# A change to a kernel

A Trainium2 kernel in Tile for eight cores. Each change is traced through the code before it is run; then its result is given, and at the end why.

## The inputs

From the reference program:

~~~python
kernel_name = 'mk_flamingo_gated_d1_seqx_r4_e39b7e'
~~~

The reference program's inputs, by name, type and shape, before any split over the cores:

~~~text
x: bfloat16 [8, 512, 256]
ctx_1024: bfloat16 [8, 1601, 256]
g_xattn: bfloat16 [1]
g_ffn: bfloat16 [1]
L0_xattn_Wq: bfloat16 [256, 256]
L0_xattn_Wk: bfloat16 [256, 256]
L0_xattn_Wv: bfloat16 [256, 256]
L0_xattn_Wo: bfloat16 [256, 256]
L0_ffn_router_w: bfloat16 [8, 256]
L0_ffn_w1: bfloat16 [8, 256, 1024]
L0_ffn_w2: bfloat16 [8, 1024, 256]
~~~

## The kernel

This version passes the check below. Parts that the changes do not touch are left out, as marked.

~~~python
import concourse.bass as bass
import concourse.tile as tile
from concourse import mybir
from concourse.libnrt import PhysicalAddress, get_dma_mask_from_physical, logical_to_physical_core_id
F32 = mybir.dt.float32
BF = mybir.dt.bfloat16
U32 = mybir.dt.uint32
I16 = mybir.dt.int16
AF = mybir.ActivationFunctionType
ALU = mybir.AluOpType
AX = mybir.AxisListType
PSUM = bass.MemoryType.PSUM
B, N, C, L = 8, 512, 256, 1601
H, DH = 16, 16
# ... lines 15 to 18 left out
LT = 13
LTAIL = L - 12 * 128
EPS = 1e-5
def input_shard_spec():
    core = ("core_a", "core_b", "hbm")
    return {"x": (core, None, None), "ctx_1024": (core, None, None)}
def kernel(tc, ins, outs):
# ... lines 26 to 30 left out
    with st:
        sb = st.enter_context(tc.tile_pool(name="sb", bufs=1))
        sm = st.enter_context(tc.tile_pool(name="sm", bufs=4))
        psS = st.enter_context(tc.tile_pool(name="psS", bufs=3, space=PSUM))
        psA = st.enter_context(tc.tile_pool(name="psA", bufs=1, space=PSUM))
        ph1 = contextlib.ExitStack()
        ap = ph1.enter_context(tc.tile_pool(name="ap", bufs=1))
        ep = ph1.enter_context(tc.tile_pool(name="ep", bufs=9))
# ... lines 39 to 43 left out
            return psS.tile([128, 1024], F32, name=name, tag="S")
# ... lines 45 to 47 left out
        for nm in ("Wq", "Wk", "Wv", "Wo"):
            wraw[nm] = ap.tile([128, 2, C], BF, name="raw" + nm)
        ctx_sb = ap.tile([128, LT, C], BF, name="ctx_sb")
# ... lines 51 to 57 left out
        load_w("Wk", 0, 1)
        load_ctx(0, 0, 2)
        load_w("Wq", 0, 1)
        load_ctx(0, 2, 4)
        load_w("Wv", 0, 2)
        load_ctx(1, 0, 4)
        load_ctx(2, 0, 4)
        nc.sync.dma_start(out=ctx_sb[:LTAIL, 12, :], in_=ctx[0, 1536:L, :])
        load_w("Wq", 1, 2)
        load_w("Wk", 1, 2)
        load_w("Wo", 0, 2)
        g_sb = sb.tile([128, 2], BF, name="g_sb")
        nc.sync.dma_start(out=g_sb[:, 0:1], in_=ins["g_xattn"][None, :].broadcast_to([128, 1]))
        nc.sync.dma_start(out=g_sb[:, 1:2], in_=ins["g_ffn"][None, :].broadcast_to([128, 1]))
# ... lines 72 to 88 left out
        nc.scalar.activation(warm[:], warm[:], AF.Exp)
# ... lines 90 to 94 left out
        nc.vector.tensor_copy(pidx[:], pid_i[:])
        iot = sb.tile([128, CAP], BF, name="iot")
        nc.vector.tensor_copy(iot[:], iot_i[:])
        ident = sb.tile([128, 128], BF, name="ident")
        nc.vector.tensor_scalar(ident[:], iot[:, :128], pidx[:], None, op0=ALU.is_equal)
        hm = sb.tile([128, 4], F32, name="hm")
        nc.vector.tensor_reduce(hm[:], ident[:].rearrange("p (m w c) -> p w m c", m=2, c=16), op=ALU.add, axis=AX.XY)
        hm8 = sb.tile([128, 8], F32, name="hm8")
        nc.vector.tensor_reduce(hm8[:], ident[:].rearrange("p (h c) -> p h c", c=16), op=ALU.add, axis=AX.X)
        mhalf = sb.tile([128, 4], F32, name="mhalf")
        nc.vector.memset(mhalf[:], -0.5)
        eul = sb.tile([128, 4], F32, name="eul")
# ... lines 107 to 113 stand in the diff
        iots = sb.tile([128, 2 * CAP - 128], BF, name="iots")
        iotp, iotr = iots[:, CAP - 128:], iots[:, 0:CAP]
        nc.gpsimd.tensor_scalar_add(iots[:, 0:CAP - 128], iot_i[:, 128:CAP], 1.0)
        nc.gpsimd.tensor_scalar_add(iots[:, CAP - 128:], iot_i[:], 1.0)
        wT = {nm: sb.tile([128, 2, 256], BF, name="T" + nm) for nm in ("Wq", "Wk", "Wv", "Wo")}
        ctxT = [ap.tile([128, LT * 128], BF, name=f"ctxT{c}") for c in range(2)]
        kT = [ap.tile([128, LT * 128], BF, name=f"kT{c}") for c in range(2)]
        xnT = [ap.tile([128, N], BF, name=f"xnT{c}") for c in range(2)]
        qm = [[ap.tile([128, N], BF, name=f"qm{c}{w}") for w in range(4)] for c in range(2)]
        qraw = [ap.tile([128, N], BF, name=f"qraw{c}") for c in range(2)]
        rows = [128] * 12 + [LTAIL]
        vcopy, acopy = nc.vector.tensor_copy, nc.scalar.copy
        def wtrans(nm, a0, a1, copy, scale=None):
            w = (a1 - a0) * 128
            p = wtile([128, 2, w], BF, "wTp")
            for a in range(a0, a1):
                for d in range(2):
                    nc.tensor.transpose(p[:, d, (a - a0) * 128:(a - a0 + 1) * 128],
                                        wraw[nm][:, a, d * 128:(d + 1) * 128], ident[:])
            if scale is None:
                return lambda: copy(wT[nm][:, :, a0 * 128:a1 * 128], p[:])
            return lambda: nc.vector.tensor_scalar_mul(wT[nm][:, :, a0 * 128:a1 * 128], p[:], scale)
        def groups(g):
            ts = list(range(4 * g, min(4 * g + 4, LT)))
            return ts, sum(rows[t] for t in ts)
        def ctx_transpose(g, copy):
            ts, tot = groups(g)
            p = wtile([128, 2, 512], BF, "cTp")
            for i, t in enumerate(ts):
                for c in range(2):
                    nc.tensor.transpose(p[:, c, i * 128:i * 128 + rows[t]],
                                        ctx_sb[:rows[t], t, c * 128:(c + 1) * 128], ident[:rows[t], :rows[t]])
            def out():
                for c in range(2):
                    copy(ctxT[c][:, 512 * g:512 * g + tot], p[:, c, :tot])
            return out
        def k_proj(g, c, copy, p=None, halves=False):
            ts, tot = groups(g)
            if p is None:
                p = wtile([128, 512], F32, "kp")
# ... lines 154 to 165 stand in the diff
                        nc.tensor.matmul(p[:rows[t], i].rearrange("p a b -> p (a b)"), ctxT[d][:, t * 128:t * 128 + rows[t]],
                                         wT["Wv"][:, d, c * 128:(c + 1) * 128], start=(d == 0), stop=(d == 1))
                r, t0, nt = rows[ts[0]], ts[0], len(ts)
                return lambda: copy(V[:r, t0:t0 + nt, 8 * c:8 * c + 8, 0:16], p[:r, :nt])
            if halves:
                part(0, 2)
                return lambda: part(2, 4)
            return part(0, 4)
        def q_proj(c):
            p = wtile([128, N], F32, "qp")
            for d in range(2):
                nc.tensor.matmul(p[:], wT["Wq"][:, d, c * 128:(c + 1) * 128], xnT[d][:],
                                 start=(d == 0), stop=(d == 1))
            def out():
                nc.vector.tensor_scalar_mul(qm[c][0][:], p[:], hm[:, 0:1])
                nc.vector.tensor_copy(qraw[c][:], p[:])
            return out
        def q_mask(c, w):
            nc.gpsimd.tensor_scalar(qm[c][w][:], qraw[c][:], hm[:, w:w + 1], None, op0=ALU.mult)
        def mean_rstd(mv, rs, src, j0, j1):
            for j in range(j0, j1):
                s6 = sm.tile([128, nc.vector.BN_STATS_DIM], F32, name="s6")
                nc.vector.bn_stats(s6[:], src[:, j, :])
# ... lines 189 to 194 left out
        aTs = sb.tile([128, 2, 8, 64], BF, name="aTs")
        aTr = sb.tile([128, 2, 8, 64], BF, name="aTr")
# ... lines 197 to 201 left out
        cc = ccs.enter_context(tc.collective(replica_groups=RG, shared_outs=[xTr[:], aTr[:]], sems=3))
        arrive = []
        def exchange(dst, src):
            recv = cc.sems[len(arrive)]
            inc = cc.remote_dma_broadcast_einops(dst, src, remote_sem=recv, rearrange="R P S F -> S P R F")
            arrive.append((recv, inc, dst))
            cc.wait_inc(recv, inc, acquire=[dst])
        def x_transpose(c):
            p = wtile([128, N], BF, "xTp2")
            for j in range(4):
                nc.tensor.transpose(p[:, j * 128:(j + 1) * 128], x_sb[:, j, c * 128:(c + 1) * 128], ident[:])
            return lambda: vcopy(xTs[:, :, c, :], p[:].rearrange("p (r i) -> p r i", r=8))
        def x_send():
            exchange(xTr[:].rearrange("p r c i -> p r (c i)"), xTs[:].rearrange("p r c i -> p r (c i)"))
# ... lines 216 to 222 left out
            return psS.tile([128, 2, 1024], BF, name=name, tag="S")
# ... lines 224 to 228 left out
        def transposes(srcs):
            ps = [wtile([128, 512], BF, "tp") for _ in range(2)]
            for i, src in enumerate(srcs):
                for c in range(2):
                    nc.tensor.transpose(ps[c][:, i * 128:(i + 1) * 128], src[:, c * 128:(c + 1) * 128], ident[:])
            return ps
        spin(3)
        s6s = [sm.tile([128, nc.vector.BN_STATS_DIM], F32, name="s6") for _ in range(4)]
# ... lines 237 to 248 left out
        wk_out = wtrans("Wk", 0, 1, acopy)
        wk_out()
        wq_out = wtrans("Wq", 0, 1, acopy)
# ... lines 252 to 254 left out
        for j in range(2):
            nc.vector.tensor_scalar(xn[j][:], x_sb[:, j, :], mv1[:, j, 0:1], rs1[:, j:j + 1],
                                    op0=ALU.subtract, op1=ALU.mult)
        vcopy(ctxT[1][:, 0:512], ct[1][:])
        acopy(ctxT[0][:, 0:512], ct[0][:])
        nc.vector.scalar_tensor_tensor(nmr[:], mv1b[:, 1:2, 0], -1.0, rs1b[:, 1:2], op0=ALU.mult, op1=ALU.mult)
        nc.vector.tensor_scalar(xn[2][:], x_sb[:, 2, :], mv1b[:, 0, 0:1], rs1b[:, 0:1], op0=ALU.subtract, op1=ALU.mult)
        nc.scalar.activation(xn[3][:], x_sb[:, 3, :], AF.Identity, bias=nmr[:], scale=rs1b[:, 1:2])
        spin(2)
        wvp = stile("wvp").bitcast(BF)[:, 0:512].rearrange("p (d w) -> p d w", d=2)
        for a in range(2):
            for d in range(2):
                nc.tensor.transpose(wvp[:, d, a * 128:(a + 1) * 128], wraw["Wv"][:, a, d * 128:(d + 1) * 128], ident[:])
        acopy(wT["Wv"][:], wvp)
        xt = transposes([xn[j][:] for j in range(4)])
        k_out = k_proj(0, 0, acopy, stile("kp0")[:, 0:512])
        vcopy(xnT[0][:], xt[0][:])
        acopy(xnT[1][:], xt[1][:])
        q_out = q_proj(0)
# ... lines 274 to 276 left out
        for i in range(4):
            for c in range(2):
                nc.tensor.transpose(ct1[:, c, i * 128:(i + 1) * 128], ctx_sb[:, 4 + i, c * 128:(c + 1) * 128], ident[:])
        for c in range(2):
            vcopy(ctxT[c][:, 512:1024], ct1[:, c, :])
        gth = sb.tile([128, 2], F32, name="gth")
        def gates():
            nc.scalar.activation(gth[:], g_sb[:], AF.Exp, scale=2.0)
            nc.vector.tensor_scalar_add(gth[:], gth[:], 1.0)
            nc.vector.reciprocal(gth[:], gth[:])
            nc.vector.tensor_scalar(gth[:], gth[:], -2.0, 1.0, op0=ALU.mult, op1=ALU.add)
# ... lines 288 to 296 left out
        def tables():
            nc.vector.tensor_copy(identf[:], ident[:8, :8])
# ... lines 299 to 304 left out
        def halves(dst, src):
            nc.vector.tensor_copy(dst[:, :, 0, :], src[:])
            nc.vector.tensor_tensor(dst[:, :, 1, :], src[:], dst[:, :, 0, :], op=ALU.subtract)
        def router_weights():
            p = wtile([128, 2, 8], F32, "wrTp")
            for c in range(2):
                nc.tensor.transpose(p[:, c, :], wrf[:, c * 128:(c + 1) * 128], identf[:])
            def out():
                nc.vector.tensor_copy(wrT[:, :, 0:8], p[:])
                halves(wx, wrT)
            return out
        def router_mix():
            p = wtile([128, 2, 9], F32, "wap")
            for d in range(2):
                for a in range(2):
                    for q in range(2):
                        nc.tensor.matmul(p[:, d, :], wraw["Wo"][:, a, d * 128:(d + 1) * 128], wx[:, a, q, :],
                                         start=(a == 0 and q == 0), stop=(a == 1 and q == 1))
            def out():
                nc.vector.tensor_scalar_mul(waf[:], p[:], gth[:, 0:1])
# ... lines 325 to 367 stand in the diff
            rd = sm.tile([128, 4, 4], F32, name="rd")
            nc.vector.reciprocal(rd[:], acc[:, :, :, 16])
            for k in range(2):
                lo = 128 * c + 64 * k + 16 * w
                nc.vector.tensor_tensor(attn[:, :, lo:lo + 32].rearrange("p a (b c) -> p a b c", c=16),
                                        acc[:, :, 2 * k:2 * k + 2, 0:16],
# ... lines 374 to 396 stand in the diff
        def x_tokens(c, r):
            nc.gpsimd.tensor_copy(xF[:, c, 128 * r:128 * r + 128].rearrange("p (r i) -> p r i", r=2), xTr[:, 2 * r:2 * r + 2, c, :])
        def partial_logits(which):
            for n in which:
                src, w, c = terms[n]
                for j in range(4):
                    for q in range(2):
                        nc.tensor.matmul(lp[:, j, :], src[:, c, j::4], w[:, c, q, :], start=(n == 0 and j == 0 and q == 0),
                                         stop=(n == 3 and q == 1), skip_group_check=True)
        def partial_residual(j):
            for c in range(2):
                nc.tensor.matmul(x1p[j // 2][:, j % 2, c * 128:(c + 1) * 128], xF[:, c, j::4], ident[:],
                                 start=(j % 2 == 0 and c == 0), stop=False, skip_group_check=True)
            nc.tensor.matmul(x1p[j // 2][:, j % 2, :], aF[:, 0, j::4], wT["Wo"][:, 0, :], start=False, stop=False,
                             skip_group_check=True)
        def heads_transpose(c):
            p = wtile([128, N], BF, "aTp")
            pv = p[:].rearrange("q (j t) -> q j t", j=4)
            for j in range(4):
                nc.tensor.transpose(pv[:, j, :], attn[:, j, c * 128:(c + 1) * 128], ident[:])
            return lambda: vcopy(aTs[:, c].rearrange("p r i -> p (r i)"), p[:])
# ... lines 418 to 424 left out
        def reach(q, c, src, tot):
            def piece(o):
                n = min(256, tot - o)
                sq16 = ap.tile([128, 256], BF, name="sq16")
                nc.gpsimd.tensor_tensor(sq16[:, 0:n], src[:, o:o + n], src[:, o:o + n], op=ALU.mult)
                nc.gpsimd.tensor_tensor(far[:, q, c, 0:n].bitcast(I16), far[:, q, c, 0:n].bitcast(I16),
                                        sq16[:, 0:n].bitcast(I16), op=ALU.max)
            return [lambda o=o: piece(o) for o in range(0, tot, 256)]
        def reach_k(g, c):
            tot = groups(g)[1]
            return reach(0, c, kT[c][:, 512 * g:512 * g + tot], tot)
        def reach_q(c):
            return reach(1, c, qraw[c][:], N)
        def reach_fold(w):
            return lambda: nc.gpsimd.tensor_tensor(far[:, :, :, 0:w].bitcast(I16), far[:, :, :, 0:w].bitcast(I16),
                                                   far[:, :, :, w:2 * w].bitcast(I16), op=ALU.max)
        def reach_heads():
            nc.vector.tensor_reduce(qk[:], far[:, :, :, 0:64], op=ALU.max, axis=AX.X)
            nc.vector.tensor_tensor(qk[:, 0], qk[:, 0], qk[:, 1], op=ALU.mult)
            for c in range(2):
                nc.vector.tensor_scalar(qkh[:, c, :], hm8[:], qk[:, 0, c:c + 1], None, op0=ALU.mult)
        def reach_bound():
            p = wtile([128, 16], F32, "bp")
            nc.tensor.matmul(p[:], ones[:], qkh[:].rearrange("p c h -> p (c h)"), start=True, stop=True)
            def out():
                nc.vector.tensor_reduce(bound[:], p[:], op=ALU.max, axis=AX.X)
# ... lines 451 to 460 stand in the diff
                 64: lambda: heads_transpose(0), 67: lambda: (lambda: exchange(aTr[:, 0], aTs[:, 0])),
                 68: lambda: gates, 70: lambda: wtrans("Wo", 0, 2, vcopy, gth[:, 0:1]), 73: lambda: tables,
                 76: lambda: router_weights(), 79: lambda: router_mix()}
        assert LAG % 2 == 0
        def in_two(i, func, g, c):
            def first():
                second = func(g, c, vcopy, halves=True)
                assert i + 1 not in extra
                extra[i + 1] = second
            extra[i] = first
        for i, func, g, c in ((20, k_proj, 0, 1), (25, v_proj, 0, 1), (29, k_proj, 1, 1), (36, v_proj, 1, 1),
                              (41, k_proj, 2, 1), (46, v_proj, 2, 1), (50, k_proj, 3, 1), (53, v_proj, 3, 1)):
            extra.pop({50: 51, 53: 54}.get(i, i))
# ... lines 474 to 480 stand in the diff
            pieces += [(ready, f) for f in group]
        extra[91] = lambda: reach_heads
        extra[93] = reach_bound
        for i in range(LEAD):
            scores(i)
        late = None
        for i in range(NS + LAG):
            flip[1] = i >= 4
            if i < NS:
                e_inst = expo(i)
                if i == 0:
                    load_experts(e_inst)
                    k1_out = k_proj(1, 0, vcopy)
                    k1_out()
                if True:
                    sums(i)
            if late is not None:
                late()
# ... lines 499 to 506 stand in the diff
                scores(i + LEAD)
            if i == 0:
                late = v_proj(0, 0, vcopy)
            if i in extra:
                late = extra[i]()
            if i == NS:
                x1p = [stile(f"x1p{k}")[:, 0:512].rearrange("p (j c) -> p j c", c=C) for k in range(2)]
                lpt = wtile([128, 64], F32, "lpt")
                lp = lpt[:, 0:36].rearrange("p (j e) -> p j e", e=9)
                partial_logits((0, 1, 2))
            if i - LAG >= 0:
                weighted(i - LAG)
        flip[1] = False
        hp = stile("aTp").bitcast(BF)[:, 0:512]
        for j in range(4):
            nc.tensor.transpose(hp[:, j * 128:(j + 1) * 128], attn[:, j, 128:256], ident[:])
        vcopy(aTs[:, 1].rearrange("p r i -> p (r i)"), hp)
        exchange(aTr[:, 1], aTs[:, 1])
        ccs.close()
        ph1.close()
        fp = st.enter_context(tc.tile_pool(name="fp", bufs=1, reuse_waits="tile"))
# ... lines 528 to 533 left out
        for j in range(4):
            nc.tensor.matmul(x1p[j // 2][:, j % 2, :], aF[:, 1, j::4], wT["Wo"][:, 1, :], start=False, stop=True,
                             skip_group_check=True)
# ... lines 537 to 548 left out
        nc.vector.tensor_tensor(m2[:], lg[:, :, 8], lg[:, :, 8], op=ALU.mult)
# ... lines 550 to 556 left out
        for j in range(4):
            junk2 = sm.tile([128, C], BF, name="junk2")
            nc.scalar.activation(junk2[:], x1p[j // 2][:, j % 2, :], AF.Square, accum_out=sq[j // 2][:, j % 2:j % 2 + 1])
        x1 = sb.tile([128, 4, C], F32, name="x1")
        for k in range(2):
            nc.scalar.copy(x1[:, 2 * k:2 * k + 2, :], x1p[k])
        def variance(k, between=lambda: None):
            nc.vector.tensor_scalar(sq[k][:], sq[k][:], 1.0 / C, EPS, op0=ALU.mult, op1=ALU.add)
# ... lines 565 to 568 left out
        nc.vector.tensor_tensor(oh[:], iot8[:].unsqueeze(1).unsqueeze(1).broadcast_to([128, 4, 2, 8]),
                                ixf[:].unsqueeze(3).broadcast_to([128, 4, 2, 8]), op=ALU.is_equal)
# ... lines 571 to 574 left out
        pp = wtile([128, 4, 8], F32, "pp")
        for j in range(4):
            nc.tensor.matmul(pp[:, j, :], tri[:], mask[:, j, :], start=(j == 0), stop=(j == 0), skip_group_check=True)
            for k in range(j):
                nc.tensor.matmul(pp[:, j, :], ones[:], mask[:, k, :], start=False, stop=(k == j - 1),
                                 skip_group_check=True)
# ... lines 581 to 585 left out
        def positions():
            nc.vector.tensor_scalar(cnt_w[:], cn[:], 128.0, float(CAP), op0=ALU.max, op1=ALU.min)
            nc.vector.scalar_tensor_tensor(pos[:], pp[:], 1.0, maskf[:], op0=ALU.add, op1=ALU.mult)
# ... lines 589 to 609 left out
        for k in range(2):
            nc.vector.scalar_tensor_tensor(nm2[k][:], lg[:, 2 * k:2 * k + 2, 8], -1.0, rs2[k][:], op0=ALU.mult, op1=ALU.mult)
        for k in range(2):
            nc.vector.tensor_tensor(dl[:, 2 * k:2 * k + 2], dl[:, 2 * k:2 * k + 2], rs2[k][:], op=ALU.mult)
        xn2 = [sb.tile([128, C], BF, name=f"xn2{j}") for j in range(4)]
        for j in range(2):
            nc.scalar.activation(xn2[2 + j][:], x1[:, 2 + j, :], AF.Identity, bias=nm2[1][:, j:j + 1], scale=rs2[1][:, j:j + 1])
            nc.vector.tensor_scalar(xn2[j][:], x1[:, j, :], rs2[0][:, j:j + 1], nm2[0][:, j:j + 1],
                                    op0=ALU.mult, op1=ALU.add)
# ... lines 619 to 621 left out
        def mix(between=()):
            other = list(between) + [lambda: None] * 5
            nc.gpsimd.tensor_tensor(dl[:], eul[:], dl[:], op=ALU.pow)
            other.pop(0)()
            nc.vector.tensor_scalar_add(cw[:, :, 0], dl[:], 1.0)
            other.pop(0)()
            nc.vector.reciprocal(cw[:, :, 0], cw[:, :, 0])
            other.pop(0)()
            nc.vector.tensor_tensor(cw[:, :, 1], cw[:, :, 0], dl[:], op=ALU.mult)
            other.pop(0)()
            nc.vector.tensor_scalar_mul(cw[:], cw[:], gth[:, 1:2])
            nc.vector.tensor_tensor(tmpc[:], oh[:], cw[:].unsqueeze(3).broadcast_to([128, 4, 2, 8]), op=ALU.mult)
# ... lines 634 to 644 left out
        G = fp.tile([128, 12, N], BF, name="G")
        y = fp.tile([128, 12, C], BF, name="y")
        def gather(e):
# ... lines 648 to 653 left out
            xe = sm.tile([128, 2, CAP], BF, name="xe")
# ... lines 655 to 672 left out
        def weigh(e):
            w = permw[e // 2 % 2]
            for j in range(4):
                if e % 2 == 0:
                    nc.vector.tensor_scalar(w[:, j, 0:CAP], perm[:, e, j, :], comb[:, j, e:e + 1], None, op0=ALU.mult)
                else:
                    nc.vector.tensor_scalar(w[:, j, CAP:], iotr, pos[:, j, e:e + 1], comb[:, j, e:e + 1],
                                            op0=ALU.is_equal, op1=ALU.mult)
        def scatter(k):
            w, a = (permw[k // 2 % 2], 256 * (k % 2)) if k < 8 else (permw[k % 2], 128)
            p = wtile([128, N], BF, "gp")
            for j in range(4):
                nc.tensor.transpose(p[:, j * 128:(j + 1) * 128], w[:, j, a:a + 128], ident[:])
            nc.vector.tensor_copy(G[:, k, :], p[:])
# ... lines 687 to 691 left out
        def mm2r(pr):
            p = wtile([128, C], F32, "yp")
            for m in range(8):
                for q in range(2):
                    e = 2 * pr + q
                    nc.tensor.matmul(p[64 * q:64 * q + 64, :], hid[e % NH][:, m, 128:192], w2_sb[:, e, m, :],
                                     start=(m == 0), stop=(m == 7))
            nc.vector.tensor_copy(y[:, 8 + pr, :], p[:])
# ... lines 700 to 702 left out
        raised = sb.tile([128, 8, 64], BF, name="raised")
# ... lines 704 to 707 left out
        mode = sb.tile([128, 1], mybir.dt.int32, name="mode")
# ... lines 709 to 714 left out
        for e in range(E):
            if e + 1 < E:
                xes[e + 1] = gather(e + 1)
            mm1(e, xes.pop(e))
# ... lines 719 to 734 left out
        for pr in range(2, 4):
            mm2r(pr)
# ... lines 737 to 739 left out
        def combine(j, ks, first, last):
            for k in ks:
                nc.tensor.matmul(op[:, j, :], G[:, k, j * 128:(j + 1) * 128], y[:, k, :], start=(first and k == ks[0] and j % 2 == 0),
                                 stop=(last and k == ks[-1]), skip_group_check=True)
# ... lines 744 to 768 left out
        rp = st.enter_context(tc.tile_pool(name="rp", bufs=1))
        def more_slots(e, base):
            shift = rp.tile([128, 4], F32, name="shift", bufs=2)
            nc.vector.tensor_scalar_sub(shift[:], pos[:, :, e], float(base))
            po = [rp.tile([128, 4, 128], BF, name=f"po{k}", tag=f"po{k}") for k in range(2)]
            for j in range(4):
                for k, w in enumerate((maskf, comb)):
                    nc.vector.tensor_scalar(po[k][:, j, :], iotp[:, 0:128], shift[:, j:j + 1], w[:, j, e:e + 1],
                                            op0=ALU.is_equal, op1=ALU.mult)
# ... lines 778 to 797 left out
            for j in range(4):
                nc.tensor.transpose(gp[:, j * 128:(j + 1) * 128], po[1][:, j, :], ident[:])
# ... lines 800 to 807 left out
                for h in range(2):
                    inc = c3.remote_dma_broadcast_einops(every[h][:], fin[:, h], remote_sem=c3.sems[h],
                                                         repeat="R p f -> S p R f")
                    c3.wait_inc(c3.sems[h], inc, acquire=[every[h][:]])
                    for b in range(8):
                        nc.gpsimd.dma_start(out=out[b].rearrange("(r t j) c -> t r j c", r=8, j=4)[:, :, 2 * h:2 * h + 2, :],
                                            in_=every[h][16 * b:16 * b + 16].rearrange("t r (j c) -> t r j c", c=C))
        def with_max(grp):
            acc = psA.tile([128, 4, 4, 17], F32, name="accm", tag="A")
            nc.tensor.matmul(acc[:].rearrange("p a b c -> p (a b c)"), zeros[:, :128], zeros[:, :272],
                             start=True, stop=False, skip_group_check=True)
            c = grp // 2
# ... lines 820 to 829 stand in the diff
                    nc.vector.tensor_scalar_mul(st3[:r, 0:1], st3[:r, 0:1], -1.0 / 16.0)
                    exm = rp.tile([128, 512], BF, name="exm", bufs=3)
                    nc.scalar.activation(exm[:r], sp[:r], AF.Exp, bias=st3[:r, 0:1], scale=1.0 / 16.0,
                                         accum_out=st3[:r, 1:2])
                    nc.vector.reciprocal(st3[:r, 2:3], st3[:r, 1:2])
                    vsm = rp.tile([128, 17], BF, name="vsm", bufs=3)
# ... lines 836 to 842 stand in the diff
            with tc.If(nc_mode == 1):
                for e in range(E):
                    count = nc.values_load(cnt_i[0:1, e:e + 1], engines=GE, min_val=0, max_val=N)
                    for base in (CAP, CAP + 128, CAP + 256):
                        with tc.If(count > base):
                            more_slots(e, base)
                op = stile("op1").rearrange("p (j c) -> p j c", c=C)
                for j in range(4):
                    combine(j, list(range(12)), True, True)
                nc.vector.tensor_tensor(fin[:].rearrange("p h (j c) -> p (h j) c", c=C), op, x1[:], op=ALU.add)
# ... lines 853 to 859 stand in the diff
                xnT, qm, qraw = spare[0:2], [spare[2:6], spare[6:10]], spare[10:12]
                for g in range(3):
                    nc.gpsimd.dma_start(out=ctx_sb[:, 4 * g:4 * g + 4, :],
                                        in_=ctx[0, 512 * g:512 * (g + 1), :].rearrange("(p j) c -> p j c", j=4))
                nc.gpsimd.dma_start(out=ctx_sb[:LTAIL, 12, :], in_=ctx[0, 1536:L, :])
                nc.vector.memset(V[:, :, :, 16:17], 1.0)
                xt = transposes([xn[j][:] for j in range(4)])
                for c in range(2):
                    vcopy(xnT[c][:], xt[c][:])
                for c in range(2):
                    q_proj(c)()
                    for w in range(1, 4):
                        q_mask(c, w)
                for g in range(4):
                    ctx_transpose(g, vcopy)()
                    for c in range(2):
                        k_proj(g, c, vcopy)()
                        v_proj(g, c, vcopy)()
                for grp in range(4):
                    with_max(grp)
                for c in range(2):
                    heads_transpose(c)()
                with tc.collective(replica_groups=RG, shared_outs=[aTr[:]], sems=2, alternate_barrier_sems=True) as cc:
                    arrive = []
                    for c in range(2):
                        exchange(aTr[:, c], aTs[:, c])
# ... lines 886 to 888 left out
                for j in range(4):
                    partial_residual(j)
                    nc.tensor.matmul(x1p[j // 2][:, j % 2, :], aF[:, 1, j::4], wT["Wo"][:, 1, :], start=False, stop=True,
                                     skip_group_check=True)
                vcopy(lg[:], lp)
                for k in range(2):
                    vcopy(x1[:, 2 * k:2 * k + 2, :], x1p[k])
# ... lines 896 to 898 left out
                vcopy(ixf[:], ix[:, :, 0:2])
                nc.vector.tensor_tensor(oh[:], iot8[:].unsqueeze(1).unsqueeze(1).broadcast_to([128, 4, 2, 8]),
                                        ixf[:].unsqueeze(3).broadcast_to([128, 4, 2, 8]), op=ALU.is_equal)
                nc.vector.tensor_tensor(m2[:], lg[:, :, 8], lg[:, :, 8], op=ALU.mult)
                nc.vector.tensor_tensor(dl[:], mx[:, :, 1], mx[:, :, 0], op=ALU.subtract)
                for j in range(4):
                    junk2 = sm.tile([128, C], BF, name="junk2")
                    nc.scalar.activation(junk2[:], x1[:, j, :], AF.Square, accum_out=sq[j // 2][:, j % 2:j % 2 + 1])
                for k in range(2):
                    variance(k)
                    nc.vector.scalar_tensor_tensor(nm2[k][:], lg[:, 2 * k:2 * k + 2, 8], -1.0, rs2[k][:], op0=ALU.mult, op1=ALU.mult)
                    nc.vector.tensor_tensor(dl[:, 2 * k:2 * k + 2], dl[:, 2 * k:2 * k + 2], rs2[k][:], op=ALU.mult)
                for j in range(4):
                    nc.vector.tensor_scalar(xn2[j][:], x1[:, j, :], rs2[j // 2][:, j % 2:j % 2 + 1],
                                            nm2[j // 2][:, j % 2:j % 2 + 1], op0=ALU.mult, op1=ALU.add)
                mix()
                xt = transposes([xn2[j][:] for j in range(4)])
                for c in range(2):
                    vcopy(xnT[c][:], xt[c][:])
                dense = perm[:].rearrange("p e j s -> p (e j s)")[:, 0:8 * N].rearrange("p (m n) -> p m n", n=N)
                for e in range(E):
# ... lines 920 to 926 left out
                    for j in range(4):
# ... lines 928 to 930 left out
                        nc.vector.scalar_tensor_tensor(x1[:, j, :], p[:], comb[:, j, e:e + 1], x1[:, j, :], op0=ALU.mult, op1=ALU.add)
                vcopy(fin[:].rearrange("p h (j c) -> p (h j) c", c=C), x1[:])
                deliver()
~~~

## The check

Each version is built for the chip and then run in the instruction-level simulator with its race detector on. The run must end, and the outputs must be finite and agree with the reference within bounds. A version can fail by a data race, a semaphore race, a deadlock, NaN or inf, wrong values, a read of memory that it has not written, or a refusal by the build. The simulator fills memory that was never written with NaN and refuses most reads of bytes that still belong to an earlier tile. Tile gives a tile its slot at its first write; tiles of one tag take their slots in the order in which the code first writes them, while other ready work may be reordered; a deadlock over slots is found when the kernel is built.

## Change 1, to the kernel above

~~~diff
--- before.py
+++ after.py
@@ -107,7 +107,8 @@
         nc.vector.memset(eul[:], 2.718281828459045)
         zeros = sb.tile([128, 512], BF, name="zeros")
         nc.vector.memset(zeros[:], 0.0)
-        V = ap.tile([128, LT, H, 17], BF, name="V")
+        V = ap.tile([128, LT + 1, H, 17], BF, name="V")
+        khat = [sb.tile([128, 8], BF, name=f"khat{c}") for c in range(2)]
         nc.gpsimd.memset(V[:, :, :, 16:17], 1.0)
         ones = sb.tile([128, 128], BF, name="ones")
         nc.gpsimd.memset(ones[:], 1.0)
@@ -154,12 +155,26 @@
             def half(d):
                 nc.tensor.matmul(p[:, :tot], wT["Wk"][:, d, c * 128:(c + 1) * 128],
                                  ctxT[d][:, 512 * g:512 * g + tot], start=(d == 0), stop=(d == 1))
-                return lambda: copy(kT[c][:, 512 * g:512 * g + tot], p[:, :tot])
+                def out():
+                    copy(kT[c][:, 512 * g:512 * g + tot], p[:, :tot])
+                    if g == 3:
+                        nc.vector.tensor_tensor(khat[c][:], hm8[:], kT[c][:, L - 1:L].broadcast_to([128, 8]), op=ALU.mult)
+                return out
             half(0)
             return (lambda: half(1)) if halves else half(1)
         def v_proj(g, c, copy, halves=False):
             ts, tot = groups(g)
             p = wtile([128, 4, 8, 16], F32, "vp")
+            if g == 3:
+                for o, n, i, key in ((0, 64, 0, 1536), (64, 64, 0, 1536), (0, 8, 1, L - 1)):
+                    for d in range(2):
+                        src = ctxT[d][:, key:key + n] if key < L - 1 else ctxT[d][:, key:key + 1].broadcast_to([128, n])
+                        nc.tensor.matmul(p[o:o + n, i].rearrange("p a b -> p (a b)"), src, wT["Wv"][:, d, c * 128:(c + 1) * 128],
+                                         start=(d == 0), stop=(d == 1))
+                def tail():
+                    copy(V[:, 12, 8 * c:8 * c + 8, 0:16], p[:, 0])
+                    copy(V[:8, 13, 8 * c:8 * c + 8, 0:16], p[:8, 1])
+                return (lambda: tail) if halves else tail
             def part(lo, hi):
                 for i, t in list(enumerate(ts))[lo:hi]:
                     for d in range(2):
@@ -325,43 +340,69 @@
                 halves(wa, waf)
             return out
         attn = sb.tile([128, 4, C], BF, name="attn")
-        steps = [(pr, t) for pr in range(8) for t in range(LT)]
+        steps = []
+        for grp in range(4):
+            steps += [(2 * grp + u, t) for u in range(2) for t in range(12)]
+            steps += [(2 * grp, "l")] * (grp % 2 == 0) + [(2 * grp, "t")]
         NS = len(steps)
         zall = sb.tile([128, NS, 2], F32, name="zall")
         nc.gpsimd.memset(zall[:], 1.0)
         s_ps, ex_sb, vs_sb, acc_ps = {}, {}, {}, {}
+        ex_last = [ap.tile([8, 512], BF, name=f"exl{c}") for c in range(2)]
+        vs_last = [ap.tile([8, 8, 17], BF, name=f"vsl{c}") for c in range(2)]
         def scores(i):
             pr, t = steps[i]
-            r = rows[t]
             c, w = pr // 4, pr % 4
             sp = stile("s")
-            for k in range(2):
-                p0 = 64 * k
-                nc.tensor.matmul(sp[:r, k * 512:(k + 1) * 512], kT[c][p0:p0 + 64, t * 128:t * 128 + r],
-                                 qm[c][w][p0:p0 + 64, :], start=True, stop=True, tile_position=(p0, 0))
+            if t == "l":
+                nc.tensor.matmul(sp[:8, 0:512], khat[c][:], qraw[c][:], start=True, stop=True)
+            elif t == "t":
+                for u in range(2):
+                    for k in range(2):
+                        p0 = 64 * k
+                        nc.tensor.matmul(sp[p0:p0 + 64, u * 512:(u + 1) * 512], kT[c][p0:p0 + 64, 1536:1600],
+                                         qm[c][w + u][p0:p0 + 64, :], start=True, stop=True, tile_position=(p0, p0))
+            else:
+                for k in range(2):
+                    p0 = 64 * k
+                    nc.tensor.matmul(sp[:, k * 512:(k + 1) * 512], kT[c][p0:p0 + 64, t * 128:t * 128 + 128],
+                                     qm[c][w][p0:p0 + 64, :], start=True, stop=True, tile_position=(p0, 0))
             s_ps[i] = sp
         def expo(i):
-            r = rows[steps[i][1]]
+            if steps[i][1] == "l":
+                ex_sb[i] = ex_last[steps[i][0] // 4]
+                return nc.scalar.activation(ex_sb[i][:], s_ps.pop(i)[:8, 0:512], AF.Exp, scale=1.0 / 16.0)
             ex = ep.tile([128, 1024], BF, name="ex")
             ex_sb[i] = ex
-            return nc.scalar.activation(ex[:r, :], s_ps.pop(i)[:r, :], AF.Exp, scale=1.0 / 16.0)
+            return nc.scalar.activation(ex[:], s_ps.pop(i)[:], AF.Exp, scale=1.0 / 16.0)
         def sums(i):
-            r = rows[steps[i][1]]
-            for k in range(2):
+            r, n = (8, 1) if steps[i][1] == "l" else (128, 2)
+            for k in range(n):
                 junk = sm.tile([128, 512], BF, name="junk")
                 nc.vector.tensor_scalar(junk[:r, :], ex_sb[i][:r, k * 512:(k + 1) * 512], 1.0, None,
                                         op0=ALU.mult, op1=ALU.add, accum_out=zall[:r, i, k:k + 1])
         def scale_v(pair):
-            r = rows[steps[pair[0]][1]]
             zr = sm.tile([128, 2, 2], F32, name="zr")
-            nc.vector.reciprocal(zr[:r, :len(pair)], zall[:r, pair[0]:pair[-1] + 1, :])
+            nc.vector.reciprocal(zr[:, :len(pair)], zall[:, pair[0]:pair[-1] + 1, :])
             for n, i in enumerate(pair):
                 pr, t = steps[i]
-                h0 = 8 * (pr // 4) + pr % 4
+                c, w = pr // 4, pr % 4
+                h0 = 8 * c + w
+                if t == "l":
+                    nc.vector.scalar_tensor_tensor(vs_last[c][:], V[:8, 13, 8 * c:8 * c + 8, :], zr[:8, n, 0:1],
+                                                   ident[:8, :8].unsqueeze(2).broadcast_to([8, 8, 17]),
+                                                   op0=ALU.mult, op1=ALU.mult)
+                    continue
                 vs = sm.tile([128, 2, 17], BF, name="vs", bufs=8)
                 eng = nc.vector if i >= NS - 3 else nc.gpsimd
-                eng.tensor_tensor(vs[:r], V[:r, t, h0:h0 + 5:4, :],
-                                        zr[:r, n, :].unsqueeze(2).broadcast_to([r, 2, 17]), op=ALU.mult)
+                if t == "t":
+                    for k in range(2):
+                        p = slice(64 * k, 64 * k + 64)
+                        eng.tensor_tensor(vs[p], V[p, 12, h0 + 4 * k:h0 + 4 * k + 2, :],
+                                          zr[p, n, :].unsqueeze(2).broadcast_to([64, 2, 17]), op=ALU.mult)
+                else:
+                    eng.tensor_tensor(vs[:], V[:, t, h0:h0 + 5:4, :],
+                                      zr[:, n, :].unsqueeze(2).broadcast_to([128, 2, 17]), op=ALU.mult)
                 vs_sb[i] = vs
         def normalise(grp, acc):
             c, w = grp // 2, 2 * (grp % 2)
@@ -374,23 +415,37 @@
                                         rd[:, :, 2 * k:2 * k + 2].unsqueeze(3).broadcast_to([128, 4, 2, 16]), op=ALU.mult)
         def weighted(i):
             pr, t = steps[i]
-            r = rows[t]
             grp, pp = pr // 2, pr % 2
             if pp == 0 and t == 0:
                 acc_ps[grp] = psA.tile([128, 4, 4, 17], F32, name="acc", tag="A")
                 nc.tensor.matmul(acc_ps[grp][:].rearrange("p a b c -> p (a b c)"), zeros[:, :128], zeros[:, :272],
                                  start=True, stop=False, skip_group_check=True)
             acc = acc_ps[grp]
-            ex, vs = ex_sb.pop(i), vs_sb.pop(i)
             for w in ([208] if i + LAG < 60 else [160, 160] if i + LAG < NS - LEAD else []):
                 nc.tensor.matmul(acc[:].rearrange("p a b c -> p (a b c)")[:, 0:w], zeros[:, :128], zeros[:, :w],
                                  start=False, stop=False, skip_group_check=True)
-            for k in range(2):
+            if t == "l":
+                return
+            ex, vs = ex_sb.pop(i), vs_sb.pop(i)
+            if t != "t":
+                for k in range(2):
+                    for nt in range(4):
+                        nc.tensor.matmul(acc[:, nt, 2 * k + pp, :], ex[:, k * 512 + nt * 128:k * 512 + (nt + 1) * 128],
+                                         vs[:, k, :], start=False, stop=False, skip_group_check=True)
+                return
+            c, w = pr // 4, pr % 4
+            for nt in range(4):
+                nc.tensor.matmul(acc[:, nt], ex_last[c][:, nt * 128:(nt + 1) * 128],
+                                 vs_last[c][:].rearrange("p (k v) c -> p k v c", k=2)[:, :, w:w + 2, :],
+                                 start=False, stop=False, skip_group_check=True)
+            for u in range(2):
                 for nt in range(4):
-                    nc.tensor.matmul(acc[:, nt, 2 * k + pp, :], ex[:r, k * 512 + nt * 128:k * 512 + (nt + 1) * 128],
-                                     vs[:r, k, :], start=False, stop=(t == LT - 1), skip_group_check=True)
-            if pp == 1 and t == LT - 1:
-                normalise(grp, acc)
+                    for k in range(2):
+                        p0 = 64 * k
+                        nc.tensor.matmul(acc[:, nt, 2 * k + u, :],
+                                         ex[p0:p0 + 64, u * 512 + nt * 128:u * 512 + (nt + 1) * 128], vs[p0:p0 + 64, u, :],
+                                         start=False, stop=True, skip_group_check=True, tile_position=(p0, 0))
+            normalise(grp, acc)
         aF = aTr[:].rearrange("p c r i -> p c (r i)")
         xF = sb.tile([128, 2, N], BF, name="xF")
         terms = [(xF, wx, 0), (xF, wx, 1), (aF, wa, 0), (aF, wa, 1)]
@@ -451,10 +506,11 @@
                 nc.vector.tensor_scalar(flags[:, 0:1], bound[:], SAFE, 0.0, op0=ALU.is_le, op1=ALU.is_equal)
             return out
         LEAD, LAG = 3, 6
-        extra = {1: lambda: ctx_transpose(2, vcopy), 3: lambda: k_proj(2, 0, vcopy),
-                 4: lambda: v_proj(1, 0, vcopy), 6: lambda: ctx_transpose(3, vcopy), 7: lambda: k_proj(3, 0, vcopy),
-                 8: lambda: v_proj(2, 0, vcopy), 11: lambda: v_proj(3, 0, vcopy),
-                 12: lambda: wtrans("Wq", 1, 2, vcopy), 13: lambda: wtrans("Wk", 1, 2, vcopy), 15: lambda: q_proj(1), 20: lambda: k_proj(0, 1, vcopy), 25: lambda: v_proj(0, 1, vcopy),
+        extra = {1: lambda: ctx_transpose(2, vcopy), 3: lambda: k_proj(2, 0, vcopy), 4: lambda: v_proj(1, 0, vcopy),
+                 8: lambda: v_proj(2, 0, vcopy), 11: lambda: wtrans("Wq", 1, 2, vcopy), 12: lambda: wtrans("Wk", 1, 2, vcopy),
+                 13: lambda: q_proj(1), 15: lambda: ctx_transpose(3, vcopy), 17: lambda: k_proj(3, 0, vcopy),
+                 18: lambda: v_proj(3, 0, vcopy),
+                 20: lambda: k_proj(0, 1, vcopy), 25: lambda: v_proj(0, 1, vcopy),
                  29: lambda: k_proj(1, 1, vcopy), 36: lambda: v_proj(1, 1, vcopy), 41: lambda: k_proj(2, 1, vcopy),
                  46: lambda: v_proj(2, 1, vcopy), 51: lambda: k_proj(3, 1, vcopy), 54: lambda: v_proj(3, 1, vcopy),
                  56: lambda: x_transpose(0), 60: lambda: x_transpose(1), 63: lambda: x_send,
@@ -474,7 +530,7 @@
             in_two(i, func, g, c)
         pieces = []
         for ready, group in ((1, [lambda: q_mask(0, 1)]), (1, reach_q(0)), (6, reach_k(0, 0)), (6, reach_k(1, 0)),
-                             (8, reach_k(2, 0)), (12, reach_k(3, 0)), (12, [lambda: q_mask(0, 2)]), (12, [lambda: q_mask(0, 3)]), (19, reach_q(1)),
+                             (8, reach_k(2, 0)), (12, [lambda: q_mask(0, 2)]), (12, [lambda: q_mask(0, 3)]), (19, reach_k(3, 0)), (19, reach_q(1)),
                              (19, [lambda: q_mask(1, 1)]), (19, [lambda: q_mask(1, 2)]), (19, [lambda: q_mask(1, 3)]), (24, reach_k(0, 1)), (33, reach_k(1, 1)), (45, reach_k(2, 1)), (55, reach_k(3, 1)),
                              (66, [reach_fold(128)]), (66, [reach_fold(64)]),
                              (70, [lambda c=c, r=r: x_tokens(c, r) for c in range(2) for r in range(4)])):
@@ -499,8 +555,10 @@
                 late = None
             if False:
                 sums(i)
-            if 0 <= i - 2 < NS and (steps[i - 2][1] % 2 == 1 or steps[i - 2][1] == LT - 1):
-                scale_v([i - 2] if steps[i - 2][1] == LT - 1 else [i - 3, i - 2])
+            if 0 <= i - 2 < NS and steps[i - 2][1] in ("l", "t"):
+                scale_v([i - 2])
+            elif 0 <= i - 2 < NS and steps[i - 2][1] % 2 == 1:
+                scale_v([i - 3, i - 2])
             elif pieces and pieces[0][0] <= i:
                 pieces.pop(0)[1]()
             if i + LEAD < NS:
@@ -820,10 +878,10 @@
             for u in range(4):
                 p0, w = 64 * (u // 2), 2 * (grp % 2) + u % 2
                 h = 8 * c + w + 4 * (u // 2)
-                for t in range(LT):
-                    r = rows[t]
+                for t in range(LT + 1):
+                    r, key = (128, t * 128) if t < 12 else ((64, 1536), (1, L - 1))[t - 12]
                     sp = stile("sm")[:, 0:512]
-                    nc.tensor.matmul(sp[:r], kT[c][p0:p0 + 64, t * 128:t * 128 + r], qm[c][w][p0:p0 + 64, :],
+                    nc.tensor.matmul(sp[:r], kT[c][p0:p0 + 64, key:key + r], qm[c][w][p0:p0 + 64, :],
                                      start=True, stop=True, tile_position=(p0, 0))
                     st3 = rp.tile([128, 4], F32, name="st3", bufs=3)
                     nc.vector.tensor_reduce(st3[:r, 0:1], sp[:r], op=ALU.max, axis=AX.X)
@@ -836,7 +894,7 @@
                     nc.vector.tensor_scalar(vsm[:r], V[:r, t, h, :], st3[:r, 2:3], None, op0=ALU.mult)
                     for nt in range(4):
                         nc.tensor.matmul(acc[:, nt, u, :], exm[:r, nt * 128:(nt + 1) * 128], vsm[:r], start=False,
-                                         stop=(t == LT - 1), skip_group_check=True)
+                                         stop=(t == LT), skip_group_check=True)
             normalise(grp, acc)
         nc_mode = nc.values_load(mode[0:1, 0:1], engines=GE, min_val=0, max_val=2)
         with tc.If(nc_mode > 0):
@@ -853,7 +911,7 @@
                 deliver()
             with tc.If(nc_mode == 2):
                 ctx_sb = perm[:].rearrange("p e j s -> p (e j s)")[:, 0:LT * C].rearrange("p (t c) -> p t c", c=C)
-                V = G[:].rearrange("p k n -> p (k n)")[:, 0:LT * H * 17].rearrange("p (t h c) -> p t h c", h=H, c=17)
+                V = G[:].rearrange("p k n -> p (k n)")[:, 0:(LT + 1) * H * 17].rearrange("p (t h c) -> p t h c", h=H, c=17)
                 ctxT = [rp.tile([128, LT * 128], BF, name=f"ctxT{c}") for c in range(2)]
                 kT = [rp.tile([128, LT * 128], BF, name=f"kT{c}") for c in range(2)]
                 spare = [hid[i // 3][:].rearrange("p m s -> p (m s)")[:, N * (i % 3):N * (i % 3 + 1)] for i in range(12)]
~~~

### Trace

1. The diff, hunk by hunk.
 - `V` grows to `LT + 1` tiles and `khat` (bf16 [128, 8], two) is added.
 - `k_proj` for g == 3 also writes `khat[c]`; `v_proj` for g == 3 writes V tile 12 on both partition halves and tile 13 on rows 0-7.
 - `steps`, `scores`, `expo`, `sums`, `scale_v` get "l" and "t" steps; `ex_last` and `vs_last` are added.
 - `weighted` gets an "l" return and a tail of K=8 and K=64 matmuls into `acc`.
 - `extra`, `pieces` and the `scale_v` condition are retimed.
 - `with_max` and the mode-2 `V` view follow the new V layout.

2. Step numbering. Groups 0 and 2 have 24+1+1 = 26 steps, groups 1 and 3 have 25, so NS = 102. Steps 24 and 75 are "l"; 25, 50, 76 and 101 are "t". Is "l" % 2 evaluated in the loop? The test `in ("l", "t")` comes first, so strings never reach the modulo. Numeric steps come in twelves, so an odd t always pairs with its even predecessor.

3. Are the late producers early enough? `ctx_transpose(3)` runs at 15 and drains at 16; `k_proj(3, 0)` runs at 17 and drains at 18, writing `kT[0][:, 1536:1601]` and `khat[0]`. `scores(24)` is written at iteration 21 and `scores(25)` at 22. `v_proj(3, 0)` drains at 19; its V rows are read by `scale_v` at 26 and 27. For c = 1, `in_two` gives `k_proj` at 50/51, drained at 52, against `scores(75)` at 72. `v_proj(3, 1)` at 53 returns `lambda: tail`; iteration 54 evaluates it to `tail`, and 55 runs it. These close.

4. `pieces`. Pops fall on iterations 1, 2, 4, 6, ...; `q_mask(0, 2)` lands at 18, `q_mask(0, 3)` at 20, `reach_k(3, 0)` at 22. `scores(26)`, the first reader of `qm[0][2]`, is written at 23. `q_proj(1)` drains at 14, before `reach_q(1)` and the masks at 30 to 34. The eight `x_tokens` pieces run from 71 to 87, before `partial_logits` at 102. No missing writer here.

5. V and its projection. The ones column is set for all tiles by `nc.gpsimd.memset(V[:, :, :, 16:17], 1.0)`. `p[0:64, 0]`, `p[64:128, 0]` and `p[:8, 1]` are separate start/stop pairs. The third `start` clears bits of quadrant 0, but the first group is already complete, and the Trainium skill's PSUM page says only bits, not data, are cleared. The broadcast source is column 1600 repeated eight times. Values survive.

6. "l" arithmetic. `khat[c]` is `hm8` times the last key, so `sp[:8, 0:512]` holds eight head scores. `sums` uses r = 8, n = 1, and unused `zall` entries hold 1.0 from the memset. `vs_last[c]` keeps diagonal head blocks only. In `weighted`, the moving view is [8, 2, 2, 17] against an output of [128, 4, 17]: 68 elements each, in the order 2k+u. Whether the builder compares free shapes is not printed, so this stays a small doubt.

7. "t" scores. `tile_position=(p0, p0)` puts k = 0 on row tile 0 and column tile 0, and k = 1 on row tile 64 and column tile 64. Both write one bank per u, on quadrants 0-1 and 2-3. The PSUM page measures a row-tile collision for the same bank × quadrant; the quadrants here are disjoint. In `scale_v`, the V, `zr` and `vs` slices all start at partition 64k, so each instruction keeps to one quadrant start.

8. "t" accumulation. The old code had
`vs[:r, k, :], start=False, stop=(t == LT - 1)`
with K = 65 or 128 from partition 0. The new code loops nt, then k, with
`acc[:, nt, 2 * k + u, :]`, `ex[p0:p0 + 64, ...]`, `tile_position=(p0, 0)`.
For group 0, u = 0, nt = 0: k = 0 uses rows 0-63 and writes `acc` columns 0-16 on all 128 partitions. k = 1 uses rows 64-127 and writes columns 34-50 on the same partitions. `acc` is [128, 4, 4, 17] F32, 1088 bytes, hence one bank. Sixteen such matmuls alternate between row tiles 0 and 64 in bank and quadrants alike.

9. Does anything order them? All are on the tensor queue with no instruction between k = 0 and k = 1. The Trainium skill's TensorE page says matmuls with distinct row groups run concurrently, starting about 4 ns apart, while completing in order. Its PSUM page says two writes from different row tiles of one tiling mode into one bank × quadrant raise `PSUM_COLLISION` at four or more fp32 columns; here there are 17. Tile gives two tensor instructions queue order only, which does not cover row tiles. Disjoint columns do not help, since the collision is by bank × quadrant. The old `scores` sent its two row tiles to separate banks, `sp[:r, k * 512:...]`. Nothing in the new tail separates them, so the conflict recurs at steps 25, 50, 76 and 101.

10. Remaining places. `ex_last[c]` and `vs_last[c]` are written once per c and read by two groups. The mode-2 view needs 14·16·17 = 3808 of 6144 elements. `with_max` uses rows 64 and 1 of tiles 12 and 13, both written. The growth of roughly 4 KiB cannot be totalled because pools are left out.

11. Forecast. Timing and values close. The leading fault is step 9's row-tile collision in the `acc` bank, present in every run. The doubt is whether the simulator's detector models collisions between row tiles; failing that, the numbers come out right. A bank conflict is the more likely outcome.

Verdict before the run: it fails with a data race (chance of passing: 42 in 100).

### Result

The version failed with a data race.

~~~text
concourse.bass_interp.WorkerRaceCondition: Worker process crashed during simulation: 1 (exit code 1), 2 (exit code 1), 3 (exit code 1), 4 (exit code 1), 5 (exit code 1), 6 (exit code 1), 7 (exit code 1), 8 (exit code 1)
Worker 1 raised bass_rust.PsumBankConflict: PSUM bank conflict (core 0): PE WRITE(acc_472) and the earlier PE WRITE(acc_472) both use PSUM bank 7, partitions 0-31, and nothing orders them: the earlier instruction is PE instruction #806 and engine PE is only synchronized with PE instructions through #740. PSUM collision: two Tensor Engine matmuls from different row tiles (stationary operands at SBUF partitions 0 and 64, tiling mode 64x128) write the same PSUM bank quadrant (partitions 0-127 and 0-127) without ordering. The PE array runs different row tiles of one tiling mode concurrently; on tr [cut]
Prior Instruction I-1086 :  PE Matmult wait:S[Pool_88]>=59 out=[dt.float32@acc_472_set:[[272, 128], [1, 17]]] in=[dt.bfloat16@vs_991_set:[[34, 64], [1, 17]], dt.bfloat16@ex_928_set:[[1024, 64], [1, 128]]] start_tensor_calc=False stop_tensor_calc=True tile_size=(64, 128) tile_position=(0, 0) ldweights=False  layer=timed_kernel
Current Instruction I-1087 :  PE Matmult wait:S[Pool_88]>=60 out=[dt.float32@acc_472_set+34:[[272, 128], [1, 17]]] in=[dt.bfloat16@vs_991_set+2176:[[34, 64], [1, 17]], dt.bfloat16@ex_928_set+65536:[[1024, 64], [1, 128]]] start_tensor_calc=False stop_tensor_calc=True tile_size=(64, 128) tile_position=(64, 0) ldweights=False  layer=timed_kernel
Prior Instruction Traceback:
File "kernel.py", line 576, in kernel
weighted(i - LAG)
File "kernel.py", line 445, in weighted
nc.tensor.matmul(acc[:, nt, 2 * k + u, :],
~~~

## Trying a fix

Step 9 found this fault. I-1086 and I-1087 are its k = 0 and k = 1 matmuls, at tile positions (0, 0) and (64, 0), offsets 0 and 34 of `acc_472_set`, in bank 7. One K=128 matmul per (`u`, `nt`) over a half-zero `vtail` removes the pair.

~~~diff
--- before.py
+++ after.py
@@ -351,4 +351,6 @@
         ex_last = [ap.tile([8, 512], BF, name=f"exl{c}") for c in range(2)]
         vs_last = [ap.tile([8, 8, 17], BF, name=f"vsl{c}") for c in range(2)]
+        vtail = ap.tile([128, 2, 2, 17], BF, name="vtail")
+        nc.vector.memset(vtail[:], 0.0)
         def scores(i):
             pr, t = steps[i]
@@ -394,10 +396,10 @@
                                                    op0=ALU.mult, op1=ALU.mult)
                     continue
-                vs = sm.tile([128, 2, 17], BF, name="vs", bufs=8)
+                vs = vtail if t == "t" else sm.tile([128, 2, 17], BF, name="vs", bufs=8)
                 eng = nc.vector if i >= NS - 3 else nc.gpsimd
                 if t == "t":
                     for k in range(2):
                         p = slice(64 * k, 64 * k + 64)
-                        eng.tensor_tensor(vs[p], V[p, 12, h0 + 4 * k:h0 + 4 * k + 2, :],
+                        eng.tensor_tensor(vs[p, :, k, :], V[p, 12, h0 + 4 * k:h0 + 4 * k + 2, :],
                                           zr[p, n, :].unsqueeze(2).broadcast_to([64, 2, 17]), op=ALU.mult)
                 else:
@@ -441,9 +443,6 @@
             for u in range(2):
                 for nt in range(4):
-                    for k in range(2):
-                        p0 = 64 * k
-                        nc.tensor.matmul(acc[:, nt, 2 * k + u, :],
-                                         ex[p0:p0 + 64, u * 512 + nt * 128:u * 512 + (nt + 1) * 128], vs[p0:p0 + 64, u, :],
-                                         start=False, stop=True, skip_group_check=True, tile_position=(p0, 0))
+                    nc.tensor.matmul(acc[:, nt, u:u + 3:2, :], ex[:, u * 512 + nt * 128:u * 512 + (nt + 1) * 128],
+                                     vs[:, u], start=False, stop=True, skip_group_check=True)
             normalise(grp, acc)
         aF = aTr[:].rearrange("p c r i -> p c (r i)")
~~~

All 128 rows now feed one matmul, and the zero blocks keep rows 0-63 out of k = 1 and rows 64-127 out of k = 0; `u:u + 3:2` gives columns 2k+u. `vtail` adds 136 bytes a partition before padding and is reused by four groups, whose rewrites Tile orders after the reads. The risks are that space, the mixture of K=8 and K=128 matmuls, and a later fault that the stop hid. They weigh less than the closed collision. Chance of passing: 77 in 100.

The patched version was refused by the build.

~~~text
(TensorTensor: I-402)Source Kernel "test_kernel:timed_kernel"File "kernel.py",line 484 [ERROR] [NCC_EBIR039] Integer operation max with dtype int16 not supported on Pool engine - This operation/dtype combination is not supported on Pool engine. Bitwise ops (and, or, xor, not) are only supported on DVE for 32-bit integers. abs_value_int is a unary op and not valid for TensorTensor.
~~~

### A second try, on top of the first

The run prints no race in `acc`; the build's refusal of another instruction shows instead, so the first cause is not contradicted. I-402 is a TensorTensor at line 484. Counting from the diff's offset of 55, less the one line that the first patch removed, gives the second `nc.gpsimd.tensor_tensor` of `piece` in `reach`: op `max` on `far` and `sq16`, both viewed as `I16`. The message says that Pool has no integer max for int16. Change 1 did not write this line; it only retimed the calls. `reach_fold` makes the same Pool int16 max twice and would be refused next. This repair keeps the comparison of bit patterns but leaves Pool. Vector computes in fp32, which is exact for every int16, so both places move there.

~~~diff
--- before.py
+++ after.py
@@ -482,5 +482,5 @@
                 sq16 = ap.tile([128, 256], BF, name="sq16")
                 nc.gpsimd.tensor_tensor(sq16[:, 0:n], src[:, o:o + n], src[:, o:o + n], op=ALU.mult)
-                nc.gpsimd.tensor_tensor(far[:, q, c, 0:n].bitcast(I16), far[:, q, c, 0:n].bitcast(I16),
+                nc.vector.tensor_tensor(far[:, q, c, 0:n].bitcast(I16), far[:, q, c, 0:n].bitcast(I16),
                                         sq16[:, 0:n].bitcast(I16), op=ALU.max)
             return [lambda o=o: piece(o) for o in range(0, tot, 256)]
@@ -491,5 +491,5 @@
             return reach(1, c, qraw[c][:], N)
         def reach_fold(w):
-            return lambda: nc.gpsimd.tensor_tensor(far[:, :, :, 0:w].bitcast(I16), far[:, :, :, 0:w].bitcast(I16),
+            return lambda: nc.vector.tensor_tensor(far[:, :, :, 0:w].bitcast(I16), far[:, :, :, 0:w].bitcast(I16),
                                                    far[:, :, :, w:2 * w].bitcast(I16), op=ALU.max)
         def reach_heads():
~~~

No printed int16 max is left on Pool, and the values stay the same. `sq16` is now written on Pool and read on Vector, and its single slot makes the next piece wait for that read; Tile supplies both waits, and they follow program order, so no cycle is expected. The risks are a further Pool refusal in left-out lines and a fault in the simulator that the refusal hid. Chance of passing: 72 in 100.

The patched version passed the check.

The passing run confirms that the `acc` collision and the refusal of int16 max on Pool are gone; the patched version was not run on a chip. The tail's K = 64 matmuls no longer use two row tiles for `acc`, and these maxima no longer run on Pool. The `reach_fold` hunk was never tried alone, so "would be refused next" is unproven. Why the starting kernel passed, and why change 1 reached the simulator, with the same Pool maxima is not shown.

## Why change 1 failed

The rule that decides the race is on the Trainium skill's PSUM page: two TensorE writes from different row tiles of one tiling mode into one bank × quadrant need an order between them, and neither disjoint columns nor queue order gives it. Before the change each accumulating matmul took its K = 65 or 128 rows from partition 0, so no second row tile wrote `acc`. The patched version returns to that form: `vtail` is zeroed once and filled block-diagonally, and each half of the rows adds zeros to the other half's head.

The rule of the second fault comes from the build's message: as it puts it for this TensorTensor, Pool takes no int16 `max`. Vector does, and its fp32 arithmetic is exact for every int16, so the maxima of `far` keep their values.

The row-tile writes are a fault on a chip too: the PSUM page measures error 1004 at four or more fp32 columns, and here there are 17. On a chip: not run.

The trace in hindsight. Steps 8 and 9 decided the first result, and it settles step 11's doubt whether the detector models row tiles: it does.

Step 8 holds on a recount: the loops give 2·4·2 = 16 matmuls per group, and its "K = 65 or 128" also stands, as `LTAIL` is 1601 − 1536 = 65.

Step 6's small doubt about the free shapes is also settled: the patched version keeps that matmul and passes. Step 10's "roughly 4 KiB" is only a loose figure, as the added tiles come to 544 (`V`) + 2048 (`ex_last`) + 544 (`vs_last`) + 32 (`khat`) = 3168 bytes per partition before padding, and nothing turned on it.

The trace did not look at the engine and dtype of the maxima in `reach` and `reach_fold`, whose lines the change leaves alone; the refusal showed only after the first repair.

To carry over. When a change splits a contraction into row tiles, check that matmuls from different row tiles of one tiling mode never write the same PSUM bank and quadrant without a wait or an explicit drain between them. Disjoint columns and tensor-queue order do not separate them.
